# A change to a kernel

A Trainium2 kernel in raw Bass. Each change is traced through the code before it is run; then its result is given, and at the end why.

## The inputs

From the reference program:

~~~python
kernel_name = 'mk_dlrm_tower_d1_rec_r8_2c91ea'
~~~

The reference program's inputs, by name, type and shape:

~~~text
dense_ctx: float32 [1024, 16]
ids: int32 [1024, 32]
tbl_0: float32 [1250, 16]
tbl_1: float32 [125000, 16]
tbl_2: float32 [1000, 16]
tbl_3: float32 [125000, 16]
tbl_4: float32 [1000, 16]
tbl_5: float32 [12500, 16]
tbl_6: float32 [1250, 16]
tbl_7: float32 [1000, 16]
tbl_8: float32 [1000, 16]
tbl_9: float32 [125000, 16]
tbl_10: float32 [1000, 16]
tbl_11: float32 [1000, 16]
tbl_12: float32 [1250, 16]
tbl_13: float32 [125000, 16]
tbl_14: float32 [1000, 16]
tbl_15: float32 [12500, 16]
tbl_16: float32 [125000, 16]
tbl_17: float32 [1000, 16]
tbl_18: float32 [1250, 16]
tbl_19: float32 [125000, 16]
tbl_20: float32 [12500, 16]
tbl_21: float32 [1000, 16]
tbl_22: float32 [1250, 16]
tbl_23: float32 [12500, 16]
tbl_24: float32 [12500, 16]
tbl_25: float32 [125000, 16]
tbl_26: float32 [1000, 16]
tbl_27: float32 [1000, 16]
tbl_28: float32 [1000, 16]
tbl_29: float32 [1250, 16]
tbl_30: float32 [12500, 16]
tbl_31: float32 [12500, 16]
W_top1: float32 [208, 512]
b_top1: float32 [512]
W_top2: float32 [512, 256]
b_top2: float32 [256]
W_top3: float32 [256, 1]
L0_rec_W0: float32 [32, 32, 64]
L0_rec_W1: float32 [32, 64, 64]
L0_rec_W2: float32 [32, 64, 64]
~~~

## The kernel

This version passes the check below.

~~~python
import concourse.bass as bass
from concourse import mybir
from contextlib import ExitStack
COPIES = "CCCCDABDABDABDABCDABCDABCDABCD"
LIST_PARTS = ((0, 16, 0, 5, 3, 4), (0, 16, 1, 16, 4, 4), (0, 16, 0, 18, 4, 3), (0, 8, 1, 0, 1, 4), (8, 8, 1, 4, 3, 4))
LAYER0_TILES = (0, 1, 2, 3, 4)
MATES = 104
def field_of(copy):
    return 8 * "ABCD".index(COPIES[copy // 8]) + copy % 8
def cin_tower_kernel(nc, dense_t, ids, table, first_row, w_top1, b_top1, w_top2, b_top2, w_top3,
                     w0_in, w0_swapped_in, w1_in, w2_in, y_out):
    fp32, i32 = mybir.dt.float32, mybir.dt.int32
    ALU, ACT = mybir.AluOpType, mybir.ActivationFunctionType
    P = 128
    _, PERIODS, GATHERS = ids.shape
    FIELDS = len(first_row)
    EMB = table.shape[1]
    HID = w1_in.shape[2]
    CTX, BATCH = dense_t.shape
    TOP1, TOP2 = w_top1.shape[1], w_top2.shape[1]
    BT = BATCH // PERIODS
    HALF = 512
    PART = HALF // 2
    N = 2 * HALF
    DH = EMB // 2
    QUAD = P // FIELDS
    PAIR = 2
    EMBS = 2
    TILES = FIELDS // QUAD
    STEPS = 2 * TILES
    UNITS = 2
    QUADS = TILES // UNITS
    SUBS = 2 * PERIODS
    L0 = len(LAYER0_TILES)
    RING0 = 5
    GROUPS = [(0, 4), (4, 4)]
    FIRST = [(0, 2), (2, 2), (4, 1), (5, 3)]
    BUFFERS = 3
    LISTS = 3
    RING = 5
    YV, FIELD = 96, 96
    LENGTH = 8 * len(COPIES)
    LAST = PERIODS - 1
    def streams(j):
        if j == 0:
            return [(1, 0), (1, 1)]
        if j == SUBS - 1:
            return [(2, j - 1), (2, j)]
        return [(1, j + 1), (2, j - 1)]
    def slot_of(layer, s):
        return max(s - 1, 0) if layer == 1 else min(s + 1, SUBS - 1)
    def vector_units(j):
        a, b = streams(j)
        if 1 <= j < SUBS - 1:
            a, b = b, a
        if j == 1:
            return [(*stream, half, u) for half in range(2) for stream in (a, b) for u in range(UNITS)]
        if j == SUBS - 1:
            return [(*stream, half, u) for stream in (a, b) for half in range(2) for u in range(UNITS)]
        return [(*stream, half, u) for half in range(2) for u in range(UNITS) for stream in (a, b)]
    MADE = [unit for j in range(SUBS) for unit in vector_units(j)]
    def made(layer, s, half, u):
        return MADE.index((layer, s, half, u)) + 1
    def pairs_of(j, half, u):
        return 2 * UNITS * j + UNITS * half + u + 1
    def taken(layer, s, half, u):
        j = slot_of(layer, s)
        return pairs_of(j, half, u) if j < SUBS - 1 else made(layer, s, half, u) - pairs_of(j, 0, 0) + 1
    FIELDS_AT = {(0, 3): 2}
    SUM0 = {}
    for q in range(3, PERIODS):
        FIELDS_AT[2 * q - 5, 3] = q
    for q in range(2, PERIODS):
        SUM0[2 * q - 2, 0] = [(k, q) for k in range(3)]
        SUM0[2 * q - 2, 1] = [(k, q) for k in range(3, L0)]
    STRETCH = GATHERS // 4
    def stretches(q):
        if q < 2:
            return [(0, GATHERS, 0)]
        if q == 2:
            return [(0, 9, 0), (9, 4, pairs_of(0, 0, 0)), (13, 3, pairs_of(0, 0, 1))]
        if q == 3:
            return [(0, 5, pairs_of(0, 1, 0)), (5, 5, pairs_of(0, 1, 1))]
        return [(0, 5, 0), (5, 5, pairs_of(2, 1, 0)), (10, 6, pairs_of(3, 0, 0))]
    Y_FIRST = 13
    TOWER = [(0, 4), (4, 4), (8, 4), (12, 2), (14, 2)]
    TOWER_AT = {(11, 1): (0, 0), (13, 1): (0, 1), (15, 1): (0, 2), (17, 1): (0, 3),
                (19, 1): (1, 0), (21, 1): (1, 1), (23, 1): (1, 2), (25, 1): (1, 3),
                (27, 1): (2, 0), (29, 0): (2, 1), (29, 2): (2, 2), (30, 0): (2, 3),
                (30, 1): (3, 0), (31, 0): (3, 1)}
    def top1_stages(g):
        return 2 if TOWER[g][1] == 4 else 1
    def stages(g):
        return top1_stages(g) + 2
    def stages_before(g):
        return sum(stages(a) for a in range(g))
    def on_vector(q):
        return q < 2
    def made_before(q, k, vector):
        return sum(on_vector(a) == vector for a in range(q + 1) for b in range(L0) if (a, b) < (q, k))
    def slot(q, t):
        return q % BUFFERS * TILES + t
    def wait_for(eng, sem, value):
        if value > 0:
            eng.wait_ge(sem, value)
    with ExitStack() as ctx:
        def sb(name, shape, dt=fp32):
            return ctx.enter_context(nc.sbuf_tensor(name, shape, dt))
        def ps(name, shape):
            return ctx.enter_context(nc.psum_tensor(name, shape, fp32))
        def sem(name):
            return ctx.enter_context(nc.semaphore(name))
        w0 = sb("w0", [P, L0, HID])
        w1 = sb("w1", [P, STEPS, HID])
        w2 = sb("w2", [P, STEPS, HID])
        t1a = sb("t1a", [P, TOP1])
        t1b_yv = sb("t1b_yv", [P, TOP1])
        t1b, yv = t1b_yv[0:HID + CTX, :], t1b_yv[YV:YV + 1, :]
        t2 = sb("t2", [P, TOP1 // P, TOP2])
        t3 = sb("t3", [P, TOP2 // P])
        b1 = sb("b1", [P, TOP1 // P])
        b2 = sb("b2", [P, TOP2 // P])
        ident = sb("ident", [P, P])
        idx = sb("idx", [P, PERIODS, GATHERS], i32)
        emb = [sb(f"emb{n}", [P, GATHERS * EMB]) for n in range(EMBS)]
        rows = sb("rows", [P, BUFFERS * TILES, N])
        mates = sb("mates", [P, N])
        prod0 = sb("prod0", [P, RING0, N])
        prod = sb("prod", [P, RING, QUADS, HALF])
        base = prod0[:, 0, 0:GATHERS].bitcast(i32)
        zin12 = [sb(f"zin12{n}", [P, N]) for n in range(2)]
        zin3 = sb("zin3", [P, N])
        za = sb("za", [P, BATCH])
        zb_field = sb("zb_field", [P, N])
        zb, field = zb_field[0:HID + CTX, :], zb_field[FIELD:FIELD + FIELDS, :]
        zc = [sb(f"zc{n}", [P, BT]) for n in range(2)]
        h1 = sb("h1", [P, TOP1 // P, 4 * BT])
        h2 = sb("h2", [P, TOP2 // P, 4 * BT])
        w3_row, b2_row = mates[:, 0:TOP2], mates[0:1, TOP2:2 * TOP2]
        ones, y_last = mates[0:1, HALF:HALF + P], mates[:, HALF + P:HALF + P + 1]
        w0_swapped = h1[:, :, :].rearrange("p m b -> p (m b)")[:, 0:L0 * HID].rearrange("p (t k) -> p t k", k=HID)
        x1 = [ps(f"x1{n}", [P, HALF]) for n in "ab"]
        x2 = [ps(f"x2{n}", [P, HALF]) for n in "ab"]
        acc = [ps(f"acc{n}", [P, HALF]) for n in "ab"]
        acc0 = ps("acc0", [P, HALF])
        spread = ps("spread", [P, HALF])
        tower = spread
        top2_last, y_row = acc[1], x1[1][0:1, 0:P]
        field_dram = nc.dram_tensor("field_dram", [LISTS, LENGTH, N], fp32, kind="Internal").ap()
        s_w0, s_w0sum, s_w12 = sem("s_w0"), sem("s_w0sum"), sem("s_w12")
        s_top, s_ctx = sem("s_top"), sem("s_ctx")
        s_idx, s_base, s_at = sem("s_idx"), sem("s_base"), sem("s_at")
        s_ident0, s_ident = sem("s_ident0"), sem("s_ident")
        s_gather = [sem(f"s_gather{n}") for n in range(EMBS)]
        s_turned, s_field, s_listed = sem("s_turned"), sem("s_field"), sem("s_listed")
        s_mates = sem("s_mates")
        s_rows = [sem(f"s_rows{g}") for g in range(len(GROUPS))]
        s_first = [sem(f"s_first{t}") for t in range(len(FIRST))]
        s_prod0v, s_prod0p = sem("s_prod0v"), sem("s_prod0p")
        s_prod, s_used = sem("s_prod"), sem("s_used")
        s_l0 = sem("s_l0")
        s_x1 = [sem(f"s_x1{n}") for n in "ab"]
        s_x2 = [sem(f"s_x2{n}") for n in "ab"]
        s_z1, s_z2, s_z3 = sem("s_z1"), sem("s_z2"), sem("s_z3")
        s_eight, s_four, s_half12, s_half3 = sem("s_eight"), sem("s_four"), sem("s_half12"), sem("s_half3")
        s_za, s_zb, s_zc = sem("s_za"), sem("s_zb"), sem("s_zc")
        s_tower, s_act, s_y = sem("s_tower"), sem("s_act"), sem("s_y")
        s_wide, s_ones, s_z3v = sem("s_wide"), sem("s_ones"), sem("s_z3v")
        s_last1, s_last_h1, s_last2 = sem("s_last1"), sem("s_last_h1"), sem("s_last2")
        s_last3, s_last_row, s_last_y = sem("s_last3"), sem("s_last_row"), sem("s_last_y")
        def tower_cols(g):
            first, count = TOWER[g]
            return slice(first * BT, (first + count) * BT)
        def y_of(g):
            at = tower_cols(g).start % TOP1
            return yv[:, at:at + TOWER[g][1] * BT]
        def third(p):
            upper = p % 2 if p < LAST - 1 else LAST - p
            return slice(upper * HID, (upper + 1) * HID)
        def sums_alone(s):
            return acc0 if s % 2 else acc[1]
        def last_group(g):
            return g == len(TOWER) - 1
        def top1_sums(g, j):
            width = TOWER[g][1] * BT
            return (x1[0], acc[0], *x2)[j][:, 0:width] if last_group(g) else tower[:, j * width:(j + 1) * width]
        def x_of(layer, s):
            return x2 if (layer, s) == (1, 1) else x1 if layer == 1 or s == SUBS - 1 else x2
        block = ctx.enter_context(nc.Block())
        @block.sync
        def _(sp):
            def list_fields(q):
                sp.wait_ge(s_field, q + 1)
                if q >= LISTS:
                    sp.wait_ge(s_prod, made(1, 2 * (q - LISTS), 0, UNITS - 1))
                for j, count, half, first, step, times in LIST_PARTS:
                    to = bass.AP(field_dram.tensor, (q % LISTS * LENGTH + first * 8) * N,
                                 [[HALF, 2 * count], [step * 8 * N, times], [1, HALF]])
                    part = bass.AP(zb_field[:, :].tensor, (FIELD + 2 * j) * N + half * HALF,
                                   [[N, 2 * count], [0, times], [1, HALF]])
                    sp.dma_start(to, part).then_inc(s_listed, 16)
                sp.wait_ge(s_listed, (q + 1) * len(LIST_PARTS) * 16)
            def mates_in(q):
                wait_for(sp, s_prod0v, made_before(q, 0, True))
                wait_for(sp, s_prod0p, made_before(q, 0, False))
                part = bass.AP(field_dram.tensor, (q % LISTS * LENGTH + MATES) * N, [[N, P], [1, N]])
                sp.dma_start(mates[:, :], part).then_inc(s_mates, 16)
            def spread_rows(q, t, count, done):
                part = bass.AP(field_dram.tensor, (q % LISTS * LENGTH + t) * N, [[N, P], [1, count * N]])
                to = slot(q, t)
                sp.dma_start(rows[:, to:to + count, :], part).then_inc(done, 16)
            def rows_in(q, g):
                t, count = GROUPS[g]
                if q >= BUFFERS:
                    sp.wait_ge(s_prod, made(2, 2 * (q - BUFFERS) + 1, 1, g))
                wait_for(sp, s_rows[g], (q - 1) * 16)
                spread_rows(q, t, count, s_rows[g])
            def y_send(g):
                if last_group(g):
                    sp.wait_ge(s_last_y, 1)
                else:
                    sp.wait_ge(s_act, stages_before(g + 1))
                sp.dma_start(y_out[tower_cols(g), :].rearrange("b o -> o b"), y_of(g)).then_inc(s_y, 16)
            sp.dma_start(idx[:, :, :], ids).then_inc(s_idx, 16)
            sp.dma_start(w0[:, :, :], w0_in).then_inc(s_w0, 16)
            sp.dma_start(w0_swapped, w0_swapped_in).then_inc(s_w0, 16)
            for w, w_in in ((w1, w1_in), (w2, w2_in)):
                sp.dma_start(w[:, :, :], w_in).then_inc(s_w12, 16)
            sp.dma_start(t1a[:, :], w_top1[0:P, :]).then_inc(s_top, 16)
            sp.dma_start(t1b[:, :], w_top1[P:, :]).then_inc(s_top, 16)
            sp.dma_start(t2[:, :, :], w_top2.rearrange("(t p) n -> p t n", p=P)).then_inc(s_top, 16)
            sp.dma_start(t3[:, :], w_top3.rearrange("(t p) o -> p (t o)", p=P),
                         allow_slow_non_contiguous=True).then_inc(s_top, 16)
            sp.dma_start(b1[:, :], b_top1.rearrange("(t p) -> p t", p=P),
                         allow_slow_non_contiguous=True).then_inc(s_top, 16)
            sp.dma_start(b2[:, :], b_top2.rearrange("(t p) -> p t", p=P),
                         allow_slow_non_contiguous=True).then_inc(s_top, 16)
            sp.dma_start(zb[HID:HID + CTX, :], dense_t).then_inc(s_ctx, 16)
            list_fields(0)
            mates_in(0)
            for g, (t, count) in enumerate(FIRST):
                spread_rows(0, t, count, s_first[g])
            for q in range(1, PERIODS):
                list_fields(q)
                mates_in(q)
                for g in range(len(GROUPS)):
                    rows_in(q, g)
                if q == Y_FIRST:
                    y_send(0)
                    sp.wait_ge(s_y, 16)
            sp.wait_ge(s_prod0p, (PERIODS - 2) * L0)
            sp.dma_start(w3_row, bass.AP(w_top3.tensor, w_top3.offset, [[0, P], [1, TOP2]])).then_inc(s_wide, 16)
            sp.dma_start(b2_row, b_top2.rearrange("(o n) -> o n", o=1)).then_inc(s_wide, 16)
            y_send(1)
            sp.wait_ge(s_y, 32)
            for g in range(2, len(TOWER)):
                y_send(g)
            sp.wait_ge(s_y, len(TOWER) * 16)
        @block.gpsimd
        def _(pool):
            nc.gpsimd.memset(ident[:, :], 0.0).then_inc(s_ident0, 1)
            pool.wait_ge(s_ident0, 1)
            nc.gpsimd.affine_select(out=ident[:, :], in_=ident[:, :], compare_op=ALU.not_equal, fill=1.0,
                                    base=0, pattern=[[-1, P]], channel_multiplier=1).then_inc(s_ident, 1)
            def gather(q, first, count):
                if q >= PERIODS:
                    return
                if first == 0:
                    wait_for(pool, s_turned, q - EMBS + 1)
                for j in range(first, first + count):
                    pool.indirect_dma_start(
                        out=emb[q % EMBS][:, j * EMB:(j + 1) * EMB], out_offset=None, in_=table,
                        in_offset=bass.IndirectOffsetOnAxis(ap=idx[:, q, j:j + 1], axis=0)
                    ).then_inc(s_gather[q % EMBS], 16)
            def gather_early(q):
                for first, count, pairs in stretches(q):
                    wait_for(pool, s_used, pairs)
                    gather(q, first, count)
            def product0(q, k):
                t = LAYER0_TILES[k]
                if k == 0:
                    pool.wait_ge(s_mates, (q + 1) * 16)
                for g, (start, _) in enumerate(GROUPS):
                    if t == start:
                        pool.wait_ge(s_rows[g], q * 16)
                wait_for(pool, s_l0, q * L0 + k - RING0 + 1)
                nc.gpsimd.tensor_tensor(prod0[:, (q * L0 + k) % RING0, :], rows[:, slot(q, t), :], mates[:, :],
                                        ALU.mult).then_inc(s_prod0p, 1)
            def add_halves(z, n, done):
                by_d = z.rearrange("k (b d) -> k b d", d=EMB)
                nc.gpsimd.tensor_tensor(by_d[:, :, 0:DH], by_d[:, :, 0:DH], by_d[:, :, DH:EMB], ALU.add).then_inc(s_eight, 1)
                pool.wait_ge(s_eight, n)
                nc.gpsimd.tensor_tensor(by_d[:, :, 0:QUAD], by_d[:, :, 0:QUAD], by_d[:, :, QUAD:DH], ALU.add).then_inc(s_four, 1)
                pool.wait_ge(s_four, n)
                nc.gpsimd.tensor_tensor(by_d[:, :, 0:PAIR], by_d[:, :, 0:PAIR], by_d[:, :, PAIR:QUAD], ALU.add).then_inc(done, 1)
            def halve12(p):
                pool.wait_ge(s_z1, p + 1)
                pool.wait_ge(s_z2, 2 * p + 2)
                add_halves(zin12[p % 2][:, :], p + p // 2 + 1, s_half12)
            def halve3(p):
                pool.wait_ge(s_z3, 2 * p + 2)
                if p == LAST - 1:
                    pool.wait_ge(s_half12, PERIODS)
                    add_halves(zin3[third(p), :], PERIODS + p // 2 + 1, s_half3)
                else:
                    add_halves(zin3[:, :], p + p // 2 + 2, s_half3)
            pool.wait_ge(s_at, 1)
            gather_early(0)
            pool.wait_ge(s_turned, 1)
            gather_early(1)
            pool.wait_ge(s_l0, L0)
            gather_early(2)
            gather_early(3)
            halve12(0)
            gather(3, 10, 2)
            gather(3, 3 * STRETCH, STRETCH)
            for k in range(L0):
                product0(2, k)
            gather_early(4)
            for q in range(3, PERIODS):
                for k in range(3):
                    product0(q, k)
                gather(q + 2, 0, STRETCH)
                for k in range(3, L0):
                    product0(q, k)
                gather(q + 2, STRETCH, STRETCH)
                halve12(q - 2)
                gather(q + 2, 2 * STRETCH, STRETCH)
                if q % 2 == 1:
                    halve3(q - 2)
                gather(q + 2, 3 * STRETCH, STRETCH)
            halve12(LAST - 1)
            pool.wait_ge(s_prod0p, (PERIODS - 2) * L0)
            nc.gpsimd.memset(ones, 1.0).then_inc(s_ones, 1)
            halve12(LAST)
            halve3(LAST - 1)
        @block.vector
        def _(dve):
            for f, row in enumerate(first_row):
                part = slice(f // GATHERS * BT, (f // GATHERS + 1) * BT)
                last = nc.vector.memset(base[part, f % GATHERS:f % GATHERS + 1], row)
            last.then_inc(s_base, 1)
            dve.wait_ge(s_base, 1)
            dve.wait_ge(s_idx, 16)
            base_row = base.rearrange("q (o j) -> q o j", o=1).to_broadcast([P, PERIODS, GATHERS])
            nc.vector.tensor_tensor(idx[:, :, :], idx[:, :, :], base_row, ALU.add).then_inc(s_at, 1)
            dve.wait_ge(s_w0, 32)
            nc.vector.tensor_tensor(w0[:, :, :], w0[:, :, :], w0_swapped, ALU.add).then_inc(s_w0sum, 1)
            def rows_wait(q, t):
                if q == 0:
                    for g, (start, _) in enumerate(FIRST):
                        if t == start:
                            dve.wait_ge(s_first[g], 16)
                else:
                    for g, (start, _) in enumerate(GROUPS):
                        if t == start:
                            dve.wait_ge(s_rows[g], q * 16)
            def product0(q, k):
                t = LAYER0_TILES[k]
                if k == 0:
                    dve.wait_ge(s_mates, (q + 1) * 16)
                rows_wait(q, t)
                wait_for(dve, s_l0, q * L0 + k - RING0 + 1)
                nc.vector.tensor_tensor(prod0[:, (q * L0 + k) % RING0, :], rows[:, slot(q, t), :], mates[:, :],
                                        ALU.mult).then_inc(s_prod0v, 1)
            def outer(layer, s, half, u):
                n = made(layer, s, half, u) - 1
                q, c = s // 2, s % 2
                if (layer, half, c) == (1, 0, 0):
                    for t in range(QUADS * u, QUADS * (u + 1)):
                        rows_wait(q, t)
                if u == 0:
                    dve.wait_ge((s_x1 if layer == 1 else s_x2)[half], s + 1)
                if n >= RING:
                    dve.wait_ge(s_used, taken(*MADE[n - RING]))
                at = slot(q, QUADS * u)
                parts = 2 if n == len(MADE) - 1 else 1
                count = QUADS // parts
                xs = x_of(layer, s)[half][:, :].rearrange("q (o n) -> q o n", o=1).to_broadcast([P, count, HALF])
                for t in range(0, QUADS, count):
                    nc.vector.tensor_tensor(prod[:, n % RING, t:t + count, :],
                                            rows[:, at + t:at + t + count, c * HALF:(c + 1) * HALF], xs,
                                            ALU.mult).then_inc(s_prod, 1)
            def sum_d(to, z, count, done):
                nc.vector.tensor_reduce(to[:, :], z[:, :].rearrange("k (b d) -> k b d", d=EMB)[:, :, 0:count],
                                        mybir.AxisListType.X, ALU.add).then_inc(done, 1)
            def sum12(p):
                dve.wait_ge(s_half12, p + 1)
                sum_d(za[:, p * BT:(p + 1) * BT], zin12[p % 2], PAIR, s_za)
            def sum3(p):
                if p < LAST:
                    dve.wait_ge(s_half3, (p + 1) // 2 if p < LAST - 1 else PERIODS // 2)
                if p < LAST - 1:
                    wait_for(dve, s_zb, p - 3)
                    sum_d(zc[p // 2 % 2], zin3, PAIR, s_zc)
                elif p == LAST - 1:
                    wait_for(dve, s_zb, p - 2)
                    sum_d(zc[p // 2 % 2][third(p), :], zin3[third(p), :], PAIR, s_zc)
                else:
                    s, by_d = 2 * p + 1, zin3[third(p), :].rearrange("k (b d) -> k d b", d=EMB)
                    dve.wait_ge(s_used, taken(2, s, 1, UNITS - 1))
                    nc.vector.tensor_scalar_max(by_d[:, DH:DH + DH // 2, :],
                                                sums_alone(s)[0:HID, 0:PART].rearrange("k (d b) -> k d b", b=BT),
                                                0.0).then_inc(s_z3v, 1)
                    dve.wait_ge(s_z3, 2 * p + 2)
                    dve.wait_ge(s_z3v, 1)
                    sum_d(zb[0:HID, p * BT:(p + 1) * BT], zin3[third(p), :], EMB, s_zb)
            for k in range(L0):
                product0(0, k)
            for j in range(SUBS):
                for i, unit in enumerate(vector_units(j)):
                    outer(*unit)
                    if j % 2 == 1:
                        if i == 2 and j > 1:
                            sum12(j // 2 - 1)
                        if i == 5 and j == SUBS - 1:
                            sum12(LAST)
                        if i == 6 and j > 1 and (j % 4 == 1 or j == SUBS - 1):
                            sum3(j // 2 - 1)
                if j == 0:
                    for k in range(L0):
                        product0(1, k)
            sum3(LAST)
            dve.wait_ge(s_wide, 32)
            dve.wait_ge(s_last2, 1)
            nc.vector.scalar_tensor_tensor(w3_row, top2_last[:, 0:TOP2], 0.0, w3_row, ALU.max, ALU.mult,
                                           accum_out=y_last).then_inc(s_last3, 1)
        @block.tensor
        def _(pe):
            def turn_fields(q, towers):
                wait_for(pe, s_field, q)
                wait_for(pe, s_act, towers)
                pe.wait_ge(s_gather[q % EMBS], (q // EMBS + 1) * GATHERS * 16)
                by_d = emb[q % EMBS][:, :].rearrange("b (n d) -> b d n", d=DH)
                for d in range(DH):
                    part = slice(d % QUAD * FIELDS, (d % QUAD + 1) * FIELDS)
                    mm = nc.tensor.matmul(spread[part, d // QUAD * P:(d // QUAD + 1) * P], by_d[:, d, :], ident[:, :],
                                          start=True, stop=True)
                mm.then_inc(s_turned, 1)
            def contract(to, w, operand, first, last):
                for c in range(2):
                    mm = nc.tensor.matmul(to[c * HID:(c + 1) * HID, :], w, operand[:, c * HALF:(c + 1) * HALF],
                                          start=first, stop=last)
                return mm
            def keep_busy(to, times):
                for _ in range(times):
                    nc.tensor.matmul(to, w1[:, 0:2, :].rearrange("p s k -> p (s k)"),
                                     w2[:, 0:TILES, :].rearrange("p s k -> p (s k)"), start=True, stop=True)
            def layer0(k, q):
                if on_vector(q):
                    pe.wait_ge(s_prod0v, made_before(q, k, True) + 1)
                else:
                    pe.wait_ge(s_prod0p, made_before(q, k, False) + 1)
                if k == 0:
                    wait_for(pe, s_x1[1], 2 * q)
                    wait_for(pe, s_z1, q)
                contract(acc0, w0[:, k, :], prod0[:, (q * L0 + k) % RING0, :], k == 0, k == L0 - 1).then_inc(s_l0, 1)
            def outer(j, half, u):
                units = [(*stream, half, u) for stream in streams(j)]
                pe.wait_ge(s_prod, max(made(*unit) for unit in units))
                if (half, u) == (0, 0) and j >= 2:
                    pe.wait_ge(s_x2[1], j)
                for i in range(QUADS):
                    step = half * TILES + QUADS * u + i
                    for side, (layer, s, _, _) in enumerate(units):
                        mm = nc.tensor.matmul(acc[j % 2][side * HID:(side + 1) * HID, :],
                                              (w1 if layer == 1 else w2)[:, step, :],
                                              prod[:, (made(layer, s, half, u) - 1) % RING, i, :],
                                              start=(step == 0), stop=(step == STEPS - 1))
                mm.then_inc(s_used, 1)
            def outer_alone(s, half, u):
                n = made(2, s, half, u) - 1
                pe.wait_ge(s_prod, n + 1)
                if (half, u) == (0, 0):
                    if s % 2 == 0:
                        pe.wait_ge(s_x2[1], SUBS - 1)
                    else:
                        pe.wait_ge(s_z1, PERIODS)
                for i in range(QUADS):
                    step = half * TILES + QUADS * u + i
                    if n == len(MADE) - 1 and i == QUADS // 2:
                        pe.wait_ge(s_prod, n + 2)
                    for c in range(2):
                        mm = nc.tensor.matmul(sums_alone(s)[c * HID:(c + 1) * HID, 0:PART],
                                              w2[:, step, :], prod[:, n % RING, i, c * PART:(c + 1) * PART],
                                              start=(step == 0), stop=(step == STEPS - 1))
                mm.then_inc(s_used, 1)
            def tower_step(g, stage, fields):
                first, count = TOWER[g]
                width = count * BT
                cols = tower_cols(g)
                parts = TOP1 // P // top1_stages(g)
                wait_for(pe, s_act, stages_before(g) + stage)
                pe.wait_ge(s_field, fields)
                if stage < top1_stages(g):
                    m = [slice((parts * stage + j) * P, (parts * stage + j + 1) * P) for j in range(parts)]
                    pe.wait_ge(s_za, first + count)
                    pe.wait_ge(s_zb, first + count)
                    for j in range(parts):
                        nc.tensor.matmul(top1_sums(g, j), t1a[:, m[j]], za[:, cols], start=True, stop=False)
                        mm = nc.tensor.matmul(top1_sums(g, j), t1b[:, m[j]], zb[:, cols], start=False, stop=True)
                elif stage == top1_stages(g):
                    for j in range(TOP2 // P):
                        for k in range(TOP1 // P):
                            mm = nc.tensor.matmul(tower[:, j * width:(j + 1) * width], t2[:, k, j * P:(j + 1) * P],
                                                  h1[:, k, 0:width], start=(k == 0), stop=(k == TOP1 // P - 1))
                else:
                    for k in range(TOP2 // P):
                        mm = nc.tensor.matmul(tower[0:1, 0:width], t3[:, k:k + 1], h2[:, k, 0:width],
                                              start=(k == 0), stop=(k == TOP2 // P - 1))
                mm.then_inc(s_tower, 1)
            def last_tower(g, fields):
                first, count = TOWER[g]
                cols = tower_cols(g)
                m = [slice(j * P, (j + 1) * P) for j in range(TOP1 // P)]
                pe.wait_ge(s_za, first + count)
                pe.wait_ge(s_z2, SUBS)
                pe.wait_ge(s_z3, SUBS - 2)
                for j in range(TOP1 // P):
                    nc.tensor.matmul(top1_sums(g, j), t1a[:, m[j]], za[:, cols], start=True, stop=False)
                pe.wait_ge(s_z3, SUBS - 1)
                pe.wait_ge(s_wide, 32)
                pe.wait_ge(s_ones, 1)
                nc.tensor.matmul(top2_last[:, 0:TOP2], ones, b2_row, start=True, stop=False)
                pe.wait_ge(s_zb, first + count)
                for j in range(TOP1 // P):
                    nc.tensor.matmul(top1_sums(g, j), t1b[:, m[j]], zb[:, cols], start=False,
                                     stop=True).then_inc(s_last1, 1)
                for k in range(TOP1 // P):
                    pe.wait_ge(s_last_h1, k + 1)
                    mm = nc.tensor.matmul(top2_last[:, 0:TOP2], h1[:, k, 0:count * BT], t2[:, k, :], start=False,
                                          stop=(k == TOP1 // P - 1))
                mm.then_inc(s_last2, 1)
                tower_step(g - 1, 2, fields)
                pe.wait_ge(s_last3, 1)
                nc.tensor.matmul(y_row, y_last, ident[:, :], start=True, stop=True).then_inc(s_last_row, 1)
            pe.wait_ge(s_ident, 1)
            turn_fields(0, 0)
            pe.wait_ge(s_w12, 32)
            pe.wait_ge(s_listed, len(LIST_PARTS) * 16)
            keep_busy(acc[1][:, :], 5)
            pe.wait_ge(s_w0sum, 1)
            for k in range(L0):
                layer0(k, 0)
            turn_fields(1, 0)
            keep_busy(acc[1][:, :], 5)
            pe.wait_ge(s_top, 6 * 16)
            pe.wait_ge(s_ctx, 16)
            towers, turned = 0, 2
            for j in range(SUBS):
                for i in range(2 * UNITS if j < SUBS - 1 else 4 * UNITS):
                    if j < SUBS - 1:
                        outer(j, i // UNITS, i % UNITS)
                    else:
                        outer_alone(*vector_units(j)[i][1:])
                    if (j, i) == (0, 2 * UNITS - 1):
                        for k in range(L0):
                            layer0(k, 1)
                    if (j, i) in TOWER_AT:
                        g, stage = TOWER_AT[j, i]
                        tower_step(g, stage, turned)
                        towers += 1
                    if (j, i) in FIELDS_AT:
                        turn_fields(FIELDS_AT[j, i], towers)
                        turned += 1
                    if (j, i) == (0, 2 * UNITS - 1):
                        keep_busy(acc[1][:, :], 5)
                    if (j, i) == (1, UNITS - 1):
                        pe.wait_ge(s_field, turned)
                        keep_busy(spread[:, :], 3)
                    for k, q in SUM0.get((j, i), []):
                        layer0(k, q)
            last_tower(len(TOWER) - 1, turned)
        @block.scalar
        def _(act):
            def fields_out(q):
                act.wait_ge(s_turned, q + 1)
                wait_for(act, s_listed, q * len(LIST_PARTS) * 16)
                by_d = field[:, :].rearrange("n (f g d b) -> n d g f b", f=2, g=DH // QUAD, b=BT)
                turned = spread[:, 0:2 * P].rearrange("q (g f b) -> q g f b", f=2, b=BT)
                for d in range(QUAD):
                    last = nc.scalar.activation(by_d[:, d, :, :, :], turned[d * FIELDS:(d + 1) * FIELDS, :, :, :], ACT.Copy)
                last.then_inc(s_field, 1)
            def relu_twice(to, src, done):
                for h in range(2):
                    last = nc.scalar.activation(to[h * HID:(h + 1) * HID, :], src, ACT.Relu)
                last.then_inc(done, 1)
            def relu_changed_over(to, src, done):
                for block in range(P // FIELDS):
                    of = (block + 1) % 2 * FIELDS
                    last = nc.scalar.activation(to[block * FIELDS:(block + 1) * FIELDS, :], src[of:of + FIELDS, :],
                                                ACT.Relu)
                last.then_inc(done, 1)
            def relu_by_d(to, src, c, count):
                by_d = to.rearrange("k (b d) -> k d b", d=EMB)
                return nc.scalar.activation(by_d[:, c * count:(c + 1) * count, :], src.rearrange("k (d b) -> k d b", b=BT),
                                            ACT.Relu)
            def layer0_of(s):
                return acc0[s % 2 * HID:(s % 2 + 1) * HID, :]
            def stream_of(layer, s):
                j = slot_of(layer, s)
                side = streams(j).index((layer, s))
                return acc[j % 2][side * HID:(side + 1) * HID, :]
            def input1(s, half):
                if s >= 2:
                    act.wait_ge(s_prod, made(1, 0 if s == 2 else s - 1, half, UNITS - 1))
                if half == 0:
                    act.wait_ge(s_l0, (s // 2 + 1) * L0)
                    relu_twice(x_of(1, s)[0], layer0_of(s), s_x1[0])
                else:
                    relu_changed_over(x_of(1, s)[1], layer0_of(s), s_x1[1])
            def input2(s, half):
                act.wait_ge(s_used, taken(1, s, 1, UNITS - 1))
                last = (1, 1) if s == 0 else (1, s) if s == SUBS - 1 else (2, s - 1)
                act.wait_ge(s_prod, made(*last, half, UNITS - 1))
                if half == 0:
                    relu_twice(x_of(2, s)[0], stream_of(1, s), s_x2[0])
                else:
                    relu_changed_over(x_of(2, s)[1], stream_of(1, s), s_x2[1])
            def z1(q):
                if q >= 2:
                    act.wait_ge(s_za, q - 1)
                for c in range(2):
                    last = relu_by_d(zin12[q % 2][0:HID, :], layer0_of(2 * q + c), c, DH)
                last.then_inc(s_z1, 1)
            def z2(s):
                act.wait_ge(s_used, taken(1, s, 1, UNITS - 1))
                relu_by_d(zin12[s // 2 % 2][HID:P, :], stream_of(1, s), s % 2, DH).then_inc(s_z2, 1)
            def z3(s):
                act.wait_ge(s_used, taken(2, s, 1, UNITS - 1))
                wait_for(act, s_zc, s // 4)
                if slot_of(2, s) < SUBS - 1:
                    last = relu_by_d(zin3[third(s // 2), :], stream_of(2, s), s % 2, DH)
                else:
                    for c in range(2) if s < SUBS - 1 else (1,):
                        last = relu_by_d(zin3[third(s // 2), :], sums_alone(s)[c * HID:(c + 1) * HID, 0:PART], s % 2 * 2 + c, DH // 2)
                last.then_inc(s_z3, 1)
            def zb_out(periods):
                act.wait_ge(s_zc, periods[-1] // 2 + 1)
                for p in periods:
                    nc.scalar.activation(zb[0:HID, p * BT:(p + 1) * BT], zc[p // 2 % 2][third(p), :],
                                         ACT.Copy).then_inc(s_zb, 1)
            def tower_step(g, stage):
                width = TOWER[g][1] * BT
                parts = TOP1 // P // top1_stages(g)
                act.wait_ge(s_tower, stages_before(g) + stage + 1)
                if stage == stages(g) - 1 and g >= 2:
                    act.wait_ge(s_y, 16 if g == 2 else 32)
                if stage < top1_stages(g):
                    for j in range(parts):
                        m = parts * stage + j
                        done = nc.scalar.activation(h1[:, m, 0:width], top1_sums(g, j), ACT.Relu,
                                                    bias=b1[:, m:m + 1])
                elif stage == top1_stages(g):
                    for j in range(TOP2 // P):
                        done = nc.scalar.activation(h2[:, j, 0:width], tower[:, j * width:(j + 1) * width], ACT.Relu,
                                                    bias=b2[:, j:j + 1])
                else:
                    done = nc.scalar.activation(y_of(g), tower[0:1, 0:width], ACT.Copy)
                done.then_inc(s_act, 1)
            fields_out(0)
            input1(0, 0)
            input1(1, 0)
            fields_out(1)
            input1(0, 1)
            input1(1, 1)
            z1(0)
            act.wait_ge(s_top, 6 * 16)
            input2(0, 0)
            input2(0, 1)
            input1(2, 0)
            fields_out(2)
            input1(2, 1)
            z1(1)
            z2(0)
            z2(1)
            for j in range(1, SUBS):
                if j >= 2:
                    input2(j - 1, 1)
                    if j < SUBS - 1:
                        input1(j + 1, 1)
                    if j == SUBS - 1:
                        input2(j, 0)
                        input2(j, 1)
                    z2(j)
                    z3(j - 2)
                    if j % 4 == 2 and j > 2:
                        zb_out([j // 2 - 3, j // 2 - 2])
                    if (j - 1, 3) in FIELDS_AT:
                        fields_out(FIELDS_AT[j - 1, 3])
                    if j % 2 == 1 and j < SUBS - 1:
                        z1(j // 2 + 1)
                if j < SUBS - 1:
                    input2(j, 0)
                if j < SUBS - 2:
                    input1(j + 2, 0)
                for i in range(4 * UNITS):
                    if (j, i) in TOWER_AT:
                        tower_step(*TOWER_AT[j, i])
            z3(SUBS - 2)
            zb_out([LAST - 1])
            z3(SUBS - 1)
            for j in range(TOP1 // P):
                act.wait_ge(s_last1, j + 1)
                nc.scalar.activation(h1[:, j, 0:TOWER[-1][1] * BT], top1_sums(len(TOWER) - 1, j), ACT.Relu,
                                     bias=b1[:, j:j + 1]).then_inc(s_last_h1, 1)
            tower_step(len(TOWER) - 2, 2)
            act.wait_ge(s_last_row, 1)
            nc.scalar.activation(y_of(len(TOWER) - 1), y_row, ACT.Copy).then_inc(s_last_y, 1)
def kernel(**inputs):
    import numpy as np
    import concourse.bacc as bacc
    from concourse.bass_utils import run_bass_kernel_spmd
    nc = bacc.Bacc("TRN2", target_bir_lowering=False, num_devices=1)
    given = dict(inputs)
    given["dense_t"] = np.asarray(given.pop("dense_ctx")).T
    fields = np.asarray(given["ids"]).shape[1]
    tables = [np.asarray(given.pop(f"tbl_{f}")) for f in range(fields)]
    given["table"] = np.concatenate(tables)
    first_row = [sum(len(t) for t in tables[:f]) for f in range(fields)]
    given["ids"] = np.asarray(given["ids"]).reshape(16, 64, 2, 16).transpose(2, 1, 0, 3).reshape(128, 16, 16)
    p, s = np.arange(128)[:, None], np.arange(16)[None, :]
    m = np.array([[field_of(a + t) for t in range(8)] for a in range(128)])
    h = p % 32 + 32 * ((p // 32 + s // 8) % 2)
    for name in ("L0_rec_W1", "L0_rec_W2"):
        given[name] = np.asarray(given[name])[np.tile(m, 2), h]
    w0 = np.asarray(given.pop("L0_rec_W0"))
    given["w0"], given["w0_swapped"] = np.zeros((2, 128, len(LAYER0_TILES), w0.shape[2]), w0.dtype)
    seen = set()
    for k, tile in enumerate(LAYER0_TILES):
        for q in range(128):
            a, b = field_of(q + MATES), m[q, tile]
            if (a, b) not in seen:
                given["w0"][q, k] = w0[a, b]
                if a != b:
                    given["w0_swapped"][q, k] = w0[b, a]
                seen |= {(a, b), (b, a)}
    assert len(seen) == w0.shape[0] * w0.shape[1]
    arrays, aps = {}, {}
    for name, value in given.items():
        a = np.ascontiguousarray(value)
        arrays[f"in_{name}"] = a
        aps[name] = nc.dram_tensor(f"in_{name}", a.shape, mybir.dt.from_np(a.dtype), kind="ExternalInput").ap()
    batch = inputs["ids"].shape[0]
    y = nc.dram_tensor("out_y", (batch, 1), mybir.dt.float32, kind="ExternalOutput").ap()
    cin_tower_kernel(nc, aps["dense_t"], aps["ids"], aps["table"], first_row,
                     aps["W_top1"], aps["b_top1"], aps["W_top2"], aps["b_top2"], aps["W_top3"],
                     aps["w0"], aps["w0_swapped"], aps["L0_rec_W1"], aps["L0_rec_W2"], y)
    return run_bass_kernel_spmd(nc, [arrays], core_ids=[0]).results[0]["out_y"]
~~~

## The check

Each version is built for the chip and then run in the instruction-level simulator with its race detector on. The run must end, and the outputs must be finite and agree with the reference within bounds. A version can fail by a data race, a semaphore race, a deadlock, NaN or inf, wrong values, a read of memory that it has not written, or a refusal by the build. The simulator fills memory that was never written with NaN and refuses most reads of bytes that still belong to an earlier tile. The race detector takes semaphore waits and drains, with what follows from them, as order. Queue order serves between TensorE's matmuls and transposes, except in the row-tile case below; on another engine it does not order a compute instruction's write after an earlier compute instruction's read, whatever the distance. It also counts as data races, when nothing orders them, two engines on one PSUM bank and 32-partition quadrant, reads included; two matmuls from different row tiles of one tiling mode into one bank and quadrant; and two Pool instructions in which different Q7 cores both read or both write the same 16 partitions, the cores being counted from each operand's start partition. A wait on an engine's compute instruction covers its earlier compute instructions. Most reads of SBUF or PSUM bytes last written under another tensor's name are refused, padding included.

## Change 1, to the kernel above

~~~diff
--- before.py
+++ after.py
@@ -34,7 +34,8 @@
     L0 = len(LAYER0_TILES)
     RING0 = 5
     GROUPS = [(0, 4), (4, 4)]
-    FIRST = [(0, 2), (2, 2), (4, 1), (5, 3)]
+    FIRST = [(0, 1), (1, 1), (2, 2), (4, 1), (5, 3)]
+    SIDES = ((0, 2), (1, 3, 4))
     BUFFERS = 3
     LISTS = 3
     RING = 5
@@ -153,10 +154,11 @@
         s_ident0, s_ident = sem("s_ident0"), sem("s_ident")
         s_gather = [sem(f"s_gather{n}") for n in range(EMBS)]
         s_turned, s_field, s_listed = sem("s_turned"), sem("s_field"), sem("s_listed")
+        s_field_v, s_x1_v, s_l0c = sem("s_field_v"), sem("s_x1_v"), sem("s_l0c")
         s_mates = sem("s_mates")
         s_rows = [sem(f"s_rows{g}") for g in range(len(GROUPS))]
         s_first = [sem(f"s_first{t}") for t in range(len(FIRST))]
-        s_prod0v, s_prod0p = sem("s_prod0v"), sem("s_prod0p")
+        s_prod0v, s_prod0p, s_prod0c = sem("s_prod0v"), sem("s_prod0p"), sem("s_prod0c")
         s_prod, s_used = sem("s_prod"), sem("s_used")
         s_l0 = sem("s_l0")
         s_x1 = [sem(f"s_x1{n}") for n in "ab"]
@@ -187,18 +189,30 @@
         def x_of(layer, s):
             return x2 if (layer, s) == (1, 1) else x1 if layer == 1 or s == SUBS - 1 else x2
         block = ctx.enter_context(nc.Block())
+        def list_side(eng, q, side):
+            for j, count, half, first, step, times in [LIST_PARTS[i] for i in SIDES[side]]:
+                to = bass.AP(field_dram.tensor, (q % LISTS * LENGTH + first * 8) * N,
+                             [[HALF, 2 * count], [step * 8 * N, times], [1, HALF]])
+                part = bass.AP(zb_field[:, :].tensor, (FIELD + 2 * j) * N + half * HALF,
+                               [[N, 2 * count], [0, times], [1, HALF]])
+                eng.dma_start(to, part).then_inc(s_listed, 16)
+        def fields_ready(eng, q):
+            eng.wait_ge(s_field, q + 1)
+            if q == 0:
+                eng.wait_ge(s_field_v, 1)
+        def turned_parts():
+            by_d = field[:, :].rearrange("n (f g d b) -> n d g f b", f=2, g=DH // QUAD, b=BT)
+            turned = spread[:, 0:2 * P].rearrange("q (g f b) -> q g f b", f=2, b=BT)
+            return [(by_d[:, d, :, :, :], turned[d * FIELDS:(d + 1) * FIELDS, :, :, :]) for d in range(QUAD)]
         @block.sync
         def _(sp):
             def list_fields(q):
-                sp.wait_ge(s_field, q + 1)
+                fields_ready(sp, q)
                 if q >= LISTS:
                     sp.wait_ge(s_prod, made(1, 2 * (q - LISTS), 0, UNITS - 1))
-                for j, count, half, first, step, times in LIST_PARTS:
-                    to = bass.AP(field_dram.tensor, (q % LISTS * LENGTH + first * 8) * N,
-                                 [[HALF, 2 * count], [step * 8 * N, times], [1, HALF]])
-                    part = bass.AP(zb_field[:, :].tensor, (FIELD + 2 * j) * N + half * HALF,
-                                   [[N, 2 * count], [0, times], [1, HALF]])
-                    sp.dma_start(to, part).then_inc(s_listed, 16)
+                list_side(sp, q, 0)
+                if q >= LISTS:
+                    list_side(sp, q, 1)
                 sp.wait_ge(s_listed, (q + 1) * len(LIST_PARTS) * 16)
             def mates_in(q):
                 wait_for(sp, s_prod0v, made_before(q, 0, True))
@@ -306,7 +320,6 @@
                     add_halves(zin3[:, :], p + p // 2 + 2, s_half3)
             pool.wait_ge(s_at, 1)
             gather_early(0)
-            pool.wait_ge(s_turned, 1)
             gather_early(1)
             pool.wait_ge(s_l0, L0)
             gather_early(2)
@@ -346,6 +359,14 @@
             nc.vector.tensor_tensor(idx[:, :, :], idx[:, :, :], base_row, ALU.add).then_inc(s_at, 1)
             dve.wait_ge(s_w0, 32)
             nc.vector.tensor_tensor(w0[:, :, :], w0[:, :, :], w0_swapped, ALU.add).then_inc(s_w0sum, 1)
+            def fields_half():
+                dve.wait_ge(s_turned, 1)
+                for to, src in turned_parts()[QUAD // 2:]:
+                    last = nc.vector.tensor_copy(to, src)
+                last.then_inc(s_field_v, 1)
+            def first_input():
+                dve.wait_ge(s_l0c, 1)
+                nc.vector.tensor_scalar_max(x_of(1, 0)[0][HID:P, :], acc0[0:HID, :], 0.0).then_inc(s_x1_v, 1)
             def rows_wait(q, t):
                 if q == 0:
                     for g, (start, _) in enumerate(FIRST):
@@ -361,8 +382,14 @@
                     dve.wait_ge(s_mates, (q + 1) * 16)
                 rows_wait(q, t)
                 wait_for(dve, s_l0, q * L0 + k - RING0 + 1)
-                nc.vector.tensor_tensor(prod0[:, (q * L0 + k) % RING0, :], rows[:, slot(q, t), :], mates[:, :],
-                                        ALU.mult).then_inc(s_prod0v, 1)
+                if (q, k) == (0, L0 - 1):
+                    for c, done in ((0, s_prod0c), (1, s_prod0v)):
+                        part = slice(c * HALF, (c + 1) * HALF)
+                        nc.vector.tensor_tensor(prod0[:, k, part], rows[:, slot(q, t), part], mates[:, part],
+                                                ALU.mult).then_inc(done, 1)
+                else:
+                    nc.vector.tensor_tensor(prod0[:, (q * L0 + k) % RING0, :], rows[:, slot(q, t), :], mates[:, :],
+                                            ALU.mult).then_inc(s_prod0v, 1)
             def outer(layer, s, half, u):
                 n = made(layer, s, half, u) - 1
                 q, c = s // 2, s % 2
@@ -371,6 +398,8 @@
                         rows_wait(q, t)
                 if u == 0:
                     dve.wait_ge((s_x1 if layer == 1 else s_x2)[half], s + 1)
+                    if (layer, s, half) == (1, 0, 0):
+                        dve.wait_ge(s_x1_v, 1)
                 if n >= RING:
                     dve.wait_ge(s_used, taken(*MADE[n - RING]))
                 at = slot(q, QUADS * u)
@@ -405,8 +434,10 @@
                     dve.wait_ge(s_z3, 2 * p + 2)
                     dve.wait_ge(s_z3v, 1)
                     sum_d(zb[0:HID, p * BT:(p + 1) * BT], zin3[third(p), :], EMB, s_zb)
+            fields_half()
             for k in range(L0):
                 product0(0, k)
+            first_input()
             for j in range(SUBS):
                 for i, unit in enumerate(vector_units(j)):
                     outer(*unit)
@@ -455,6 +486,12 @@
                     wait_for(pe, s_x1[1], 2 * q)
                     wait_for(pe, s_z1, q)
                 contract(acc0, w0[:, k, :], prod0[:, (q * L0 + k) % RING0, :], k == 0, k == L0 - 1).then_inc(s_l0, 1)
+            def layer0_end():
+                k = L0 - 1
+                for c, made_c, done in ((0, s_prod0c, s_l0c), (1, s_prod0v, s_l0)):
+                    pe.wait_ge(made_c, 1 if c == 0 else L0)
+                    nc.tensor.matmul(acc0[c * HID:(c + 1) * HID, :], w0[:, k, :], prod0[:, k, c * HALF:(c + 1) * HALF],
+                                     start=False, stop=True).then_inc(done, 1)
             def outer(j, half, u):
                 units = [(*stream, half, u) for stream in streams(j)]
                 pe.wait_ge(s_prod, max(made(*unit) for unit in units))
@@ -535,13 +572,16 @@
                 pe.wait_ge(s_last3, 1)
                 nc.tensor.matmul(y_row, y_last, ident[:, :], start=True, stop=True).then_inc(s_last_row, 1)
             pe.wait_ge(s_ident, 1)
+            pe.wait_ge(s_w12, 32)
+            pe.wait_ge(s_gather[0], 11 * 16)
+            keep_busy(acc[1][:, :], 2)
             turn_fields(0, 0)
-            pe.wait_ge(s_w12, 32)
             pe.wait_ge(s_listed, len(LIST_PARTS) * 16)
-            keep_busy(acc[1][:, :], 5)
+            keep_busy(acc[1][:, :], 4)
             pe.wait_ge(s_w0sum, 1)
-            for k in range(L0):
+            for k in range(L0 - 1):
                 layer0(k, 0)
+            layer0_end()
             turn_fields(1, 0)
             keep_busy(acc[1][:, :], 5)
             pe.wait_ge(s_top, 6 * 16)
@@ -576,11 +616,12 @@
             def fields_out(q):
                 act.wait_ge(s_turned, q + 1)
                 wait_for(act, s_listed, q * len(LIST_PARTS) * 16)
-                by_d = field[:, :].rearrange("n (f g d b) -> n d g f b", f=2, g=DH // QUAD, b=BT)
-                turned = spread[:, 0:2 * P].rearrange("q (g f b) -> q g f b", f=2, b=BT)
-                for d in range(QUAD):
-                    last = nc.scalar.activation(by_d[:, d, :, :, :], turned[d * FIELDS:(d + 1) * FIELDS, :, :, :], ACT.Copy)
+                for to, src in turned_parts()[:QUAD // 2 if q == 0 else QUAD]:
+                    last = nc.scalar.activation(to, src, ACT.Copy)
                 last.then_inc(s_field, 1)
+                if q < LISTS:
+                    fields_ready(act, q)
+                    list_side(act, q, 1)
             def relu_twice(to, src, done):
                 for h in range(2):
                     last = nc.scalar.activation(to[h * HID:(h + 1) * HID, :], src, ACT.Relu)
@@ -604,7 +645,10 @@
             def input1(s, half):
                 if s >= 2:
                     act.wait_ge(s_prod, made(1, 0 if s == 2 else s - 1, half, UNITS - 1))
-                if half == 0:
+                if (s, half) == (0, 0):
+                    act.wait_ge(s_l0c, 1)
+                    nc.scalar.activation(x_of(1, s)[0][0:HID, :], layer0_of(s), ACT.Relu).then_inc(s_x1[0], 1)
+                elif half == 0:
                     act.wait_ge(s_l0, (s // 2 + 1) * L0)
                     relu_twice(x_of(1, s)[0], layer0_of(s), s_x1[0])
                 else:
~~~

### Trace

1. The hunks, in order.
- `FIRST` becomes five groups; `SIDES` splits the five `LIST_PARTS` as 0, 2 and 1, 3, 4.
- New semaphores: `s_field_v`, `s_x1_v`, `s_l0c`, `s_prod0c`.
- `list_side`, `fields_ready` and `turned_parts` touch `field_dram`, `zb_field`, `spread`, `s_listed`, `s_field` and `s_field_v`.
- SP issues side 0 always, and side 1 only for q >= 3.
- Pool loses `pool.wait_ge(s_turned, 1)` before `gather_early(1)`.
- DVE gains `fields_half` (`spread`, `field`) and `first_input` (`acc0`, `x1[0]`). Product (0,4) is split over `s_prod0c` and `s_prod0v`.
- `outer(1,0,0,0)` also waits on `s_x1_v`.
- PE gains `layer0_end` and an early `keep_busy` behind `s_gather[0] >= 11 * 16`. Its `s_w12` wait moves earlier and the next `keep_busy` count becomes 4.
- ACT turns two parts for q = 0, issues side 1 for q < 3, and in `input1(0,0)` writes only the lower half of `x1[0]`.

2. Groups. The starts 0, 1, 2, 4, 5 with counts 1, 1, 2, 1, 3 cover tiles 0 to 7. `s_first` is built from `len(FIRST)`, so it has five members, each with one DMA. DVE waits in `rows_wait(0, t)` at t = 0, 1, 2, 4 in `product0`. For t = 5 it waits in the layer-1 outer over tiles 4 to 7. Every row has its wait.

3. Listing. For q = 0, SP issues 2 and ACT issues 3 copies, which gives 80 on `s_listed`. SP, PE and `fields_out(1)` all wait for 80, and that is the full sum. SP sends period 1 only after its own wait for 80, and ACT waits for 80 before turning period 1. At q = 1 the sum is 160 and at q = 2 it is 240. At q = 3 SP issues all five, up to 320. No value of `s_listed` is partial. The 96 + 2j partition starts and the destination offsets are unchanged. The slots used by ACT (q = 0, 1, 2) have no earlier reader, so the missing `s_prod` wait is not needed.

4. Fields at q = 0. FIELDS is 32 and QUAD is 4. ACT takes d = 0, 1, which are `spread` partitions 0 to 63; DVE takes d = 2, 3, which are 64 to 127. The quadrants differ. Both write partitions 96 to 127 of `zb_field` at different d columns, so no bytes are shared. `fields_ready` makes SP and ACT wait for `s_field >= 1` and `s_field_v >= 1`. Does PE overwrite `spread` in `turn_fields(1, 0)` before DVE has read it? That call waits for `s_field` 1 and not for `s_field_v`, but PE has waited for `s_listed` 80 before. Those DMAs follow `s_field_v` on both queues. Closed. The operands are fp32, and VectorE may read PSUM.

5. Pool. Does `gather_early(1)` still need `s_turned`? It fills `emb[1]` and increments `s_gather[1]`, and neither has an earlier use. Gather 0 uses `emb[0]` and `s_gather[0]`. Gather 2 waits for `s_turned >= 1` through `q - EMBS + 1`. The buffer side closes.

6. The early PE wait is `pe.wait_ge(s_gather[0], 11 * 16)`. `gather_early(0)` runs `gather(0, 0, 16)`: sixteen indirect DMAs, each `.then_inc(s_gather[q % EMBS], 16)`, with no wait between them. The total is 256 and the new wait asks for 176.

Can different increments meet it? The Trainium skill's DMA page says that the SDMA engines finish independently, that nothing orders DMAs across them, and that a count shared by DMAs in flight can be reached by later ones' early completions. With sixteen in flight, 176 can be made of increments of any of them, including partial counts of twelve or more.

Does another line fix which eleven are meant? Pool waits on nothing between the gathers. PE has waited only on `s_ident` and `s_w12`, which say nothing of gathers. The later wait for 256 in `turn_fields(0, 0)` covers the data but comes after the ambiguous wait has been met.

The other waits differ from this one. `s_w0` is awaited at its whole 32, and `s_top` at 96, its total. Each `FIRST` group has its own semaphore. `rows_in` waits for `(q - 1) * 16` before it sends the next increment. `s_gather[n]` was awaited only at multiples of 256, and the next round starts only after `s_turned`. The new wait is the only one to take a partial value of a stream in flight. No data depends on it, since `keep_busy` reads `w1` and `w2`, covered by `s_w12`. The wait itself still matches the semaphore-race description.

7. The early `keep_busy` writes `acc[1]`, then `turn_fields` writes `spread`. `acc[1]` has no reader before the outer products, which start with `start=True`. All this is TensorE queue order. The moved `s_w12` wait needs only SP's early DMAs, so it makes no cycle.

8. The last product of period 0. `s_prod0c` gets 1 for columns 0 to 511, and `s_prod0v` its fifth for the others. `made_before(1, 0, True) + 1` is 6, so the later counts hold. `layer0_end` waits for 1 and for 5. c = 0 increments `s_l0c` and c = 1 increments `s_l0` to 5. Both matmuls keep `start=False` over bits set by their own quadrants' first matmul. Counts and values close.

9. First input. ACT, in `input1(0, 0)`, does `act.wait_ge(s_l0c, 1)` and reads `layer0_of(0)`, which is `acc0[0:64, :]`. DVE does `dve.wait_ge(s_l0c, 1)` and reads `acc0[0:HID, :]`, the same bank and quadrants 0 and 1. Their outputs are `x1[0]` partitions 0 to 63 and 64 to 127, which differ.

Is one read ordered after the other? DVE does not wait for `s_x1[0]` until `outer`, after its read. ACT does not wait for `s_x1_v` at all. The only common ancestor is the matmul. The PSUM page counts a ScalarE read against a VectorE read of one bank and quadrant as a collision. This is a second fault, a bank race, open on every schedule. PE's c = 1 matmul at that time is on quadrants 2 and 3, so it does not add to it.

10. Later order. `outer(1,0,0,0)` waits for both halves of `x1[0]`. PE's next writer of `acc0`, `layer0(0, 1)`, comes after products that follow `first_input` on DVE with their semaphores. No cycle appears: ACT's `s_field_v` wait needs DVE's `fields_half`, which needs only `s_turned`, the index add and `w0`, and none of these needs ACT.

11. Weighing. Two faults stand. The wait for 176 is met before the first turn. The double read of `acc0` comes only after layer 0 of period 0. If the detector takes the Pool queue's DMA completions as ordered, the first closes and the bank race becomes the failure. The skill gives no such order, and the kernel's other waits avoid partial counts. The forecast is that the run stops at the ambiguous wait on `s_gather[0]`, a semaphore race, with the bank race on `acc0` as the second candidate.

Verdict before the run: it fails with a semaphore race (chance of passing: 4 in 100).

### Result

The version failed with a semaphore race.

~~~text
SemaphoreRace: PE (I-2279) waits for semaphore $110 s_gather0 >= 176, which can be met by Pool (I-340) (incremented it to 16), Pool (I-343) (incremented it to 32), Pool (I-346) (incremented it to 48), Pool (I-349) (incremented it to 64), Pool (I-352) (incremented it to 80), Pool (I-355) (incremented it to 96), Pool (I-358) (incremented it to 112), Pool (I-361) (incremented it to 128), Pool (I-364) (incremented it to 144), Pool (I-367) (incremented it to 160), Pool (I-370) (incremented it to 176) and also by Pool (I-355) (incremented it to 96), Pool (I-358) (incremented it to 112), Pool (I-361) (incremented it to 128), Pool (I-364) (incremented it to 144), Pool (I-367) (incremented it to 160), Pool (I-370) (incremented it to 176), Pool (I-373) (incremented it to 192), Pool (I-376) (incremented it to 208), Pool (I-379) (incremented it to 224), Pool (I-382) (incremented it to 240), Pool (I-
~~~

## Trying a fix

Step 6 found this: `s_gather0 >= 176` is eleven of the sixteen increments of `gather(0, 0, 16)`, and the cut message lists Pool (I-373) and later as substitutes. The first eleven gathers need their own semaphore, awaited whole. Step 9's `acc0` collision is mended too, by quadrant, with `input1(0, 1)` ordered behind `s_x1_v`.

~~~diff
--- before.py
+++ after.py
@@ -37,4 +37,5 @@
     FIRST = [(0, 1), (1, 1), (2, 2), (4, 1), (5, 3)]
     SIDES = ((0, 2), (1, 3, 4))
+    HEAD = 11
     BUFFERS = 3
     LISTS = 3
@@ -156,4 +157,5 @@
         s_turned, s_field, s_listed = sem("s_turned"), sem("s_field"), sem("s_listed")
         s_field_v, s_x1_v, s_l0c = sem("s_field_v"), sem("s_x1_v"), sem("s_l0c")
+        s_head = sem("s_head")
         s_mates = sem("s_mates")
         s_rows = [sem(f"s_rows{g}") for g in range(len(GROUPS))]
@@ -286,5 +288,5 @@
                         out=emb[q % EMBS][:, j * EMB:(j + 1) * EMB], out_offset=None, in_=table,
                         in_offset=bass.IndirectOffsetOnAxis(ap=idx[:, q, j:j + 1], axis=0)
-                    ).then_inc(s_gather[q % EMBS], 16)
+                    ).then_inc(s_head if q == 0 and j < HEAD else s_gather[q % EMBS], 16)
             def gather_early(q):
                 for first, count, pairs in stretches(q):
@@ -367,5 +369,8 @@
             def first_input():
                 dve.wait_ge(s_l0c, 1)
-                nc.vector.tensor_scalar_max(x_of(1, 0)[0][HID:P, :], acc0[0:HID, :], 0.0).then_inc(s_x1_v, 1)
+                for h in range(2):
+                    last = nc.vector.tensor_scalar_max(x_of(1, 0)[0][h * HID + FIELDS:(h + 1) * HID, :],
+                                                       acc0[FIELDS:HID, :], 0.0)
+                last.then_inc(s_x1_v, 1)
             def rows_wait(q, t):
                 if q == 0:
@@ -462,5 +467,5 @@
                 wait_for(pe, s_field, q)
                 wait_for(pe, s_act, towers)
-                pe.wait_ge(s_gather[q % EMBS], (q // EMBS + 1) * GATHERS * 16)
+                pe.wait_ge(s_gather[q % EMBS], ((q // EMBS + 1) * GATHERS - (0 if q % EMBS else HEAD)) * 16)
                 by_d = emb[q % EMBS][:, :].rearrange("b (n d) -> b d n", d=DH)
                 for d in range(DH):
@@ -574,5 +579,5 @@
             pe.wait_ge(s_ident, 1)
             pe.wait_ge(s_w12, 32)
-            pe.wait_ge(s_gather[0], 11 * 16)
+            pe.wait_ge(s_head, HEAD * 16)
             keep_busy(acc[1][:, :], 2)
             turn_fields(0, 0)
@@ -648,5 +653,8 @@
                 if (s, half) == (0, 0):
                     act.wait_ge(s_l0c, 1)
-                    nc.scalar.activation(x_of(1, s)[0][0:HID, :], layer0_of(s), ACT.Relu).then_inc(s_x1[0], 1)
+                    for h in range(2):
+                        last = nc.scalar.activation(x_of(1, s)[0][h * HID:h * HID + FIELDS, :], acc0[0:FIELDS, :],
+                                                    ACT.Relu)
+                    last.then_inc(s_x1[0], 1)
                 elif half == 0:
                     act.wait_ge(s_l0, (s // 2 + 1) * L0)
@@ -707,4 +715,5 @@
             input1(1, 0)
             fields_out(1)
+            act.wait_ge(s_x1_v, 1)
             input1(0, 1)
             input1(1, 1)
~~~

`s_head` ends at 176 and PE awaits all of it. `s_gather[0]` then ends its rounds at 80, 336 and so on, as the adjusted wait asks, and period 2 still follows `s_turned`. ACT reads `acc0` quadrant 0 and writes `x1[0]` quadrants 0 and 2; DVE has 1, and 1 and 3. The added ACT wait needs only DVE products whose listing is already issued, so no cycle appears. The main risk is a further hidden race in the rest of the change. Chance of passing: 84 in 100.

The patched version passed the check.

The run confirms both mends together and neither hunk alone; the patched version was not run on a chip. The wait is cured: PE takes the whole of `s_head`, still without waiting for the last five gathers. The `acc0` reads may still overlap, now in different quadrants, but as two 32-partition instructions on each engine instead of one of 64. ACT also gives up its freedom to run `input1(0, 1)` before `first_input` ends; the reads of quadrant 1 in `input1(0, 1)`, ACT's first of that quadrant in the patched version, require order against the DVE reads.

## Why change 1 failed

The rule is the one that the check's message applies: different sets of increments must not be able to meet one wait. The DMA page of the Trainium skill gives the hardware basis. Before the change PE took `s_gather[0]` only in whole rounds, with the next round held behind `s_turned`.

A second fault was mended unseen. Two engines may not be on one PSUM bank and quadrant together, reads included. Before the change ScalarE alone read `acc0` for the layer-1 inputs, so its reads could not meet VectorE's.

A chip would take no wrong data from the wait for 176. It only times `keep_busy`, which reads `w1` and `w2` behind `s_w12` and writes `acc[1]`, which later sums restart with `start=True`. The data in `emb[0]` was still guarded by the full 256.

The trace in hindsight. Step 6 decided it, and its finding holds. The result settles the doubt in step 11 for this wait: the checker does not take the completions of these sixteen gathers, in flight together on one semaphore, as ordered.

The fault of step 9 was shown by no run. On trn2 it is the graver one, since the PSUM page gives colliding reads wrong data. Steps 9 and 10 leave out a further read: `input1(0, 1)` on ScalarE takes `acc0[0:64, :]` again, with nothing to order it after `first_input`. The patched version splits the first reads by quadrant and puts a wait for `s_x1_v` before the second.

To carry over. When a change adds a wait for part of a DMA batch that shares one semaphore, check whether any other subset of the transfers in flight can reach that count. One cure is to give the transfers awaited apart their own semaphore, taken at its full total, and to recount the batch's old totals. Another is to issue the remaining transfers only after the wait, or only after the counted ones have landed.
